# A change to a kernel

A Trainium2 kernel in raw Bass. Each change is traced through the code before it is run; then its result is given, and at the end why.

## The inputs

From the reference program:

~~~python
kernel_name = 'mk_macaron_d1_jaxref_r8_0481f6'
_drawn_inputs = setup_inputs
def setup_inputs(seed: int=0):
    np.random.seed(seed)
    _w = jnp.asarray
    def _L0_attn_setup():
        import jax, jax.numpy as jnp
        import numpy as np
        key = jax.random.key(seed)
        ks = jax.random.split(key, 6)
        B_, S, D, N = (8, 512, 128, 16)
        return {'x': jax.random.normal(ks[0], (B_, S, D), dtype=jnp.float32), 'A': jax.random.normal(ks[1], (N, N), dtype=jnp.float32), 'B': jax.random.normal(ks[2], (D, N), dtype=jnp.float32), 'C': jax.random.normal(ks[3], (N, D), dtype=jnp.float32), 'W_out': jax.random.normal(ks[4], (D, D), dtype=jnp.float32) * 0.02, 'b_out': jax.random.normal(ks[5], (D,), dtype=jnp.float32) * 0.02}
    _L0_attn_in = _L0_attn_setup()
    def _L0_ffn_setup():
        import jax, jax.numpy as jnp
        import numpy as np
        D_IN, D_HID = (128, 512)
        def _ternary(key, shape):
            return jax.random.randint(key, shape, -1, 2).astype(jnp.float32)
        def _tlin(x, w, s):
            return jnp.einsum('bsi,oi->bso', x, w) * s
        key = jax.random.key(seed)
        ks = jax.random.split(key, 12)
        inv = lambda fan: 1.0 / np.sqrt(fan).astype(np.float32)
        return {'x': jax.random.normal(ks[0], (4, 256, D_IN), dtype=jnp.float32), 'w1_w': _ternary(ks[1], (D_HID, D_IN)), 'w1_s': jax.random.uniform(ks[2], (D_HID,), dtype=jnp.float32) * inv(D_IN), 'w2_w': _ternary(ks[3], (D_HID, D_IN)), 'w2_s': jax.random.uniform(ks[4], (D_HID,), dtype=jnp.float32) * inv(D_IN), 'h1_w': _ternary(ks[5], (D_HID, D_HID)), 'h1_s': jax.random.uniform(ks[6], (D_HID,), dtype=jnp.float32) * inv(D_HID), 'h2_w': _ternary(ks[7], (D_HID, D_HID)), 'h2_s': jax.random.uniform(ks[8], (D_HID,), dtype=jnp.float32) * inv(D_HID), 'w3_w': _ternary(ks[9], (D_IN, D_HID)), 'w3_s': jax.random.uniform(ks[10], (D_IN,), dtype=jnp.float32) * inv(D_HID)}
    _L0_ffn_in = _L0_ffn_setup()
    _d = {'L0_attn_x': _L0_attn_in['x'], 'L0_attn_A': _L0_attn_in['A'], 'L0_attn_B': _L0_attn_in['B'], 'L0_attn_C': _L0_attn_in['C'], 'L0_attn_W_out': _L0_attn_in['W_out'], 'L0_attn_b_out': _L0_attn_in['b_out'], 'L0_ffn_w1_w': _L0_ffn_in['w1_w'], 'L0_ffn_w1_s': _L0_ffn_in['w1_s'], 'L0_ffn_w2_w': _L0_ffn_in['w2_w'], 'L0_ffn_w2_s': _L0_ffn_in['w2_s'], 'L0_ffn_h1_w': _L0_ffn_in['h1_w'], 'L0_ffn_h1_s': _L0_ffn_in['h1_s'], 'L0_ffn_h2_w': _L0_ffn_in['h2_w'], 'L0_ffn_h2_s': _L0_ffn_in['h2_s'], 'L0_ffn_w3_w': _L0_ffn_in['w3_w'], 'L0_ffn_w3_s': _L0_ffn_in['w3_s']}
    _x0 = _d['L0_attn_x']
    _d['L0_attn_x'] = jax.random.normal(jax.random.fold_in(jax.random.key(seed), 1), (8, 512, 128), dtype=_x0.dtype)
    del _x0
    return _d
def setup_inputs(seed=0):
    import zlib
    import numpy as np
    out = dict(_drawn_inputs(seed))
    spreads = {}
    factors = {}
    for name, (base, spread) in spreads.items():
        noise = np.random.default_rng([zlib.crc32(name.encode()), seed]).standard_normal(out[name].shape)
        drawn = base * np.exp(spread * noise) if base else spread * noise
        out[name] = jnp.asarray(drawn.astype(out[name].dtype))
    for name, factor in factors.items():
        out[name] = (out[name] * factor).astype(out[name].dtype)
    return out
~~~

## The kernel

This version passes the check below. Parts that the changes do not touch are left out, as marked.

~~~python
from contextlib import ExitStack
import concourse.bass as bass
from concourse import mybir
F32 = mybir.dt.float32
F32R = mybir.dt.float32r
I32 = mybir.dt.int32
U16 = mybir.dt.uint16
ALU = mybir.AluOpType
ACT = mybir.ActivationFunctionType
P = 128
SEQS = 8
LENGTH = 512
STATES = 16
HALVES = 2
SEQH = SEQS // HALVES
# ... lines 16 to 18 left out
CHUNKS = 8
CSTEPS = STEPS // CHUNKS
SCOLS = SEQH * BLOCKS
HCOLS = CSTEPS * SCOLS
N = HALVES * HCOLS
FIRST = 3
SKIP = 1
FIRST_PASS = CHUNKS - FIRST - SKIP
HID = 512
KT = HID // P
# ... lines 29 to 34 stand in the diff
    engine.wait_ge(sem, value)
def build(nc, xT, xtok, w1T, w2T, h1T, h2T, w3T, scales, Ablk, Brep, CTrep, WoutT, ident_d, mask_d, outT):
    with ExitStack() as ctx:
        def sb(name, shape, dt=F32):
            return ctx.enter_context(nc.sbuf_tensor(name, shape, dt))
        def bank(name):
            return ctx.enter_context(nc.psum_tensor(name, [P, N], F32))
        def sem(name):
            return ctx.enter_context(nc.semaphore(name))
# ... lines 44 to 67 left out
        x1c = sb("x1c", [P, N])
        outb = sb("outb", [P, N])
        xnt_f = sb("xnt_f", [P, N])
        xnt_m = sb("xnt_m", [P, N])
        xn2 = sb("xn2", [P, N])
        xb_all = sb("xb_all", [P, CHUNKS * HCOLS])
# ... lines 74 to 77 left out
        s12h = sb("s12h", [P, KT])
        s3h = sb("s3h", [P, 1])
        ident = sb("ident", [P, P])
        mask = sb("mask", [P, 6])
        ones = sb("ones", [P, 1])
# ... lines 83 to 88 stand in the diff
        cw_mix = sb("cw_mix", [P, HALVES, P], F32R)
        part_hi = sb("part_hi", [P, 2, P], F32R)
        part_lo = sb("part_lo", [P, 2, P])
        part_own = sb("part_own", [P, 3, P])
        xt_all = x2_all
        st_f = sb("st_f", [P, QT, 6])
        st_m = sb("st_m", [P, QT, 6])
        mv_f = sb("mv_f", [P, QT, 2])
        mv_m = sb("mv_m", [P, QT, 2])
        ve_f = sb("ve_f", [P, QT])
        ve_m = sb("ve_m", [P, QT])
        rs_f = sb("rs_f", [P, QT])
        rs_m = sb("rs_m", [P, QT])
        nmean = sb("nmean", [P, QT])
        nbias = sb("nbias", [P, QT])
        spare = sb("spare", [P, 1])
        spare_act = sb("spare_act", [P, 1])
        mhalf = sb("mhalf", [P, QT])
        epsc = sb("epsc", [P, QT])
        h = sb("h", [P, HCOLS], F32R)
# ... lines 109 to 115 left out
        MI = bank("MI")
        SC = bank("SC")
        B2 = [F[2], F[0], F[1], F[3]]
        B1 = [(F[4], F[2]), (F[0], F[1]), (F[4], F[2]), (F[1], F[3])]
        B1_START = [(F[4], MI), (SC, FR), (F[1], F[3]), (F[4], MI)]
        B1_NEXT = [(F[4], MI), (SC, FR), (F[4], MI), (SC, F[0])]
# ... lines 122 to 124 left out
        B3_LAST = [SC, FR, F[4], F[0]]
# ... lines 126 to 131 left out
        ld_scan = sem("ld_scan")
# ... lines 133 to 154 left out
        rstd = {k: sem(f"rstd_{k}") for k in "fm"}
        normed = {k: sem(f"normed_{k}") for k in "fm"}
        feat = {k: sem(f"feat_{k}") for k in "fm"}
# ... lines 158 to 164 left out
        th_r = sem("th_r")
        u_r = sem("u_r")
# ... lines 167 to 173 left out
        y2_lo_pool = sem("y2_lo_pool")
        l3_mm = sem("l3_mm")
        y3_hi_r = sem("y3_hi_r")
        y3_lo_dve = sem("y3_lo_dve")
        y3_lo_pool = sem("y3_lo_pool")
# ... lines 179 to 184 stand in the diff
        step_mm = sem("step_mm")
        step_t = sem("step_t")
        step_h = sem("step_h")
        ends_r = sem("ends_r")
        h_ne_r = sem("h_ne_r")
# ... lines 190 to 208 left out
        def l1_banks(g, m, late=False):
            if late:
                return B1_LATE[m]
            if isinstance(g, int) and g <= 1:
                return (B1_START if g == 0 else B1_NEXT)[m]
# ... lines 214 to 219 stand in the diff
            return t.rearrange("p (s b) -> p s b", s=SEQH)
        def slot(c):
            return (c - FIRST) % CHUNKS if isinstance(c, int) else c - FIRST
        @block.tensor
        def _(pe):
            def split_mm(out, layer, k, m, hi, lo, first, last, gen, high=True):
                pairs = ([(w_hi, hi), (w_hi, lo)] if high else []) + ([(w_lo, hi), (w_lo, lo)] if gen else [])
                for i, (w, y) in enumerate(pairs):
                    mm = nc.tensor.matmul(out, wtile(w, layer, k, m), y, start=first and i == 0,
                                          stop=last and i == len(pairs) - 1)
                return mm
            def middle_tokens(mid, att):
                pe.wait_ge(l4_out, mid + 1)
                wait(pe, x2_r, att)
                for q in range(QT):
                    mm = nc.tensor.transpose(MI[:, q * P:(q + 1) * P], x1c[:, q * P:(q + 1) * P], ident[:, :])
                mm.then_inc(tok["m"], 1)
            def front_tokens(g):
                pe.wait_ge(x2_r, g + 1 - CHUNKS)
                wait(pe, xn_lo_r, g)
                wait(pe, y1_r, 4 * g - 2)
                wait(pe, y3_hi_r, 4 * g - 6)
                for q in range(QT):
# ... lines 243 to 249 stand in the diff
                    wait(pe, y3_hi_r, 4 * g - 6)
                for q in range(QT):
                    mm = nc.tensor.transpose(bankt[:, q * P:(q + 1) * P], src[:, q * P:(q + 1) * P], ident[:, :])
                mm.then_inc(feat[kind], 1)
            def layer1(g, m, gen, late=False):
                if m == 0:
                    pe.wait_ge(xn_lo_r, g + 1)
                if isinstance(g, int) and g == 0:
                    if m == 3:
                        pe.wait_ge(y1_r, 1)
                elif isinstance(g, int) and g == 1:
# ... lines 261 to 263 left out
                elif late:
                    if m == 0:
                        wait(pe, y3_hi_r, 4 * g)
                    if m == 2:
                        wait(pe, l4_out, g)
# ... lines 269 to 283 left out
            def layer2(g, m, gen, beside=lambda k: None, ks=range(KT)):
                if m == 0 and ks[0] == 0:
                    if isinstance(g, int) and g == 1:
# ... lines 287 to 291 left out
                if m == 2:
                    wait(pe, l4_out, g)
                for k in ks:
# ... lines 295 to 300 left out
                    mm = split_mm(B2[m][:, :], 2, k, m, y1_hi[:, k, :], y1_lo[:, k, :], k == 0, k == KT - 1, gen)
                    if k == KT - 1:
                        mm.then_inc(l2_mm, 1)
                    beside(k)
            def layer3(g, m, gen, beside=lambda k: None):
                if m == 2:
                    pe.wait_ge(u_r, 4 * g + 7)
                for k in range(KT):
# ... lines 309 to 312 left out
                    mm = split_mm(B3[m][:, :], 3, k, m, y2_hi[:, k, :], y2_lo[:, k, :], k == 0, k == KT - 1, gen)
                    if k == KT - 1:
                        mm.then_inc(l3_mm, 1)
                    beside(k)
            def layer4(g, gen):
                if isinstance(g, int) and g == 0:
                    pe.wait_ge(y3_hi_r, 3)
                else:
                    pe.wait_ge(u_r, 4 * g + 8)
                for k in range(KT):
# ... lines 323 to 327 left out
                    mm = split_mm(B4[:, :], 4, k, 0, y3_hi[:, k, :], y3_lo[:, k, :], k == 0, k == KT - 1, gen)
                mm.then_inc(l4_mm, 1)
            def last_layer3(g, ms, ks, gen):
                for m in ms:
                    for k in ks:
                        if m == 0:
                            pe.wait_ge(y2_lo_pool if k % 2 == 0 else y2_lo_dve, 2 * g + k // 2 + 1)
                        mm = split_mm(B3_LAST[m][:, :], 3, k, m, y2_hi[:, k, :], y2_lo[:, k, :], k == 0, k == KT - 1, gen)
                    if ks[-1] == KT - 1:
                        mm.then_inc(l3_mm, 1)
            def last_layer4(g, r, gen):
                def part(half, ks):
                    cut = slice(half * HCOLS, (half + 1) * HCOLS)
                    for k in ks:
                        mm = split_mm(B4_LAST[half][:, cut], 4, k, 0, y3_hi[:, k, cut], y3_lo[:, k, cut], k == 0, k == KT - 1, gen)
                    return mm
# ... lines 344 to 348 left out
                        pe.wait_ge(y3_lo_dve, (KT - 1) * g + k)
                    part(0, [k])
                    part(1, [k])
                pe.wait_ge(y3_lo_half, r + 1)
# ... lines 353 to 366 stand in the diff
                        pe.wait_ge(mixed, 3)
                    pe.wait_ge(sc_set, n + 1 + SKIP)
                wait(pe, step_h, n * CSTEPS + t)
                if t == 0:
                    states = h_first[:, :] if isinstance(c, int) and c == 0 else h[:, span(CSTEPS - 1)]
                else:
                    states = h[:, span(t - 1)]
                nc.tensor.matmul(SC[:, span(t)], a_mix[:, :], states, start=False, stop=True,
                                 skip_group_check=True).then_inc(step_mm, 1)
            def attention(gb, c):
                pe.wait_ge(step_h, (gb + FIRST_PASS + 1) * CSTEPS)
                wait(pe, x2_r, gb)
                for half in range(HALVES):
                    mm = nc.tensor.matmul(MI[:, half * HCOLS:(half + 1) * HCOLS], cw_mix[:, half, :], h[:, :],
                                          start=True, stop=True)
                mm.then_inc(att_mm, 1)
            def early_turn(g, gen, mid, scan):
                def step(t):
                    if scan is not None:
                        scan_step(scan[0], scan[1], t)
                if isinstance(g, int) and g == 1:
                    layer2(g, 0, gen, ks=range(2))
                    pe.wait_ge(y3_hi_r, KT)
                    layer2(g, 3, gen, ks=range(2))
                    layer2(g, 0, gen, ks=[2])
                    layer4(g - 1, gen)
                    layer2(g, 0, gen, ks=[KT - 1])
                else:
# ... lines 395 to 400 stand in the diff
                step(2)
                layer2(g, 3, gen, ks=range(2, KT) if isinstance(g, int) and g == 1 else range(KT))
                step(3)
# ... lines 404 to 410 stand in the diff
                layer3(g, 1, gen)
                step(6)
                layer3(g, 2, gen)
                step(7)
# ... lines 415 to 422 stand in the diff
                    nc.tensor.matmul(SC[:, :], y3_lo[:, 0, 0:P], y3_lo[:, 0, :], start=True, stop=True)
            def first_layer1():
                out = l1_banks(0, 0)
                w = [[wtile(part, layer, 0, 0) for part in (w_hi, w_lo)] for layer in (0, 1)]
# ... lines 427 to 434 left out
                for b in range(2):
                    nc.tensor.matmul(out[b][:, :], w[b][0], xn_lo[:, :], start=False, stop=False)
                    mm = nc.tensor.matmul(out[b][:, :], w[b][1], xn_lo[:, :], start=False, stop=True)
                mm.then_inc(l1_mm, 1)
# ... lines 439 to 449 left out
            def first_layer3(y, gen, *pairs):
                for k, m in pairs:
                    w = wtile(w_hi, 3, k, m)
                    low = y is y2_lo
                    mm = nc.tensor.matmul(B3_FIRST[m][:, :], w, y[:, k, :], start=k == 0 and not low,
                                          stop=k == KT - 1 and low and not gen)
                    if gen:
                        mm = nc.tensor.matmul(B3_FIRST[m][:, :], wtile(w_lo, 3, k, m), y[:, k, :], start=False,
                                              stop=k == KT - 1 and low)
                return mm
            def first_turn(gen):
# ... lines 461 to 500 left out
                to_features("f", xnt_f, FR, 2)
            def middle_turn(g, gen, c):
                mid = g - 1
# ... lines 504 to 518 left out
                middle_tokens(mid, c)
                layer2(g, 2, gen, lambda k: first_pass(3 + k // 2) if k % 2 else None)
                if c > 0:
                    to_features("f", xnt_f, FR, g + 1)
# ... lines 523 to 526 left out
                to_features("m", xnt_m, MI, mid)
                if c == 0:
                    pe.wait_ge(ends_r, 1)
                layer3(g, 0, gen, lambda k: x_times_b(mid) if k == 1 else step(0) if k == KT - 1 else None)
# ... lines 531 to 537 left out
            def last_turn(g, r, gen):
# ... lines 539 to 543 left out
                if isinstance(r, int):
# ... lines 545 to 548 left out
            def turn(k, g, gen, att, scan, joined=True):
                def step(t):
                    if scan is not None:
                        scan_step(scan[0], scan[1], t)
                def opening(i):
                    if att is not None and i == 1:
# ... lines 555 to 565 left out
                to_features("f", xnt_f, FR, g + 1)
# ... lines 567 to 580 left out
            def round_(r, gen):
                gb = r * CHUNKS
                n = gb + FIRST_PASS
                if isinstance(r, int):
                    middle_turn(CHUNKS, gen, 2)
                else:
# ... lines 587 to 593 left out
                    to_features("f", xnt_f, FR, gb + CHUNKS)
# ... lines 595 to 599 left out
                with pe.Fori(2, CHUNKS - 2) as k:
                    turn(k, gb + k + CHUNKS, gen, (gb + k + 1, k + 1), (n + k + 2, k + 2))
                turn(CHUNKS - 2, gb + 2 * CHUNKS - 2, gen, (gb + CHUNKS - 1, CHUNKS - 1), None)
                if isinstance(r, int):
                    pe.wait_ge(h_nes_r, 1)
                    nc.tensor.matmul(MI[0:1, 0:1], h_nes[:, :], ones[:, :], start=True, stop=True).then_inc(agree_mm, 1)
                last_turn(gb + 2 * CHUNKS - 1, r, gen)
            def first_round(gen):
# ... lines 608 to 610 left out
                early_turn(3, gen, 2, (0, FIRST + SKIP))
                with pe.Fori(4, FIRST_PASS + SKIP + 1) as k:
                    early_turn(k, gen, k - 1, (k - 2 - SKIP, k - 2 + FIRST))
# ... lines 614 to 616 left out
            def more_rounds(gen):
                with pe.Fori(1, ROUNDS) as r:
# ... lines 619 to 623 left out
            for q in range(QT):
                if q < QT - 1:
                    pe.wait_ge(normed_first, q + 1)
                else:
                    pe.wait_ge(normed["f"], 1)
                bankt = FR if q < QT // 2 else F[1]
                mm = nc.tensor.transpose(bankt[:, q * P:(q + 1) * P], xnt_f[:, q * P:(q + 1) * P], ident[:, :])
                if q == QT // 2 - 1:
                    mm.then_inc(feat_first, 1)
            mm.then_inc(feat["f"], 1)
# ... lines 634 to 641 left out
            pe.wait_ge(u_r, 2)
            nc.tensor.matmul(SC[:, 0:P], ct[:, :], wout[:, :], start=True, stop=True).then_inc(cw_mm, 1)
            pe.wait_ge(y1_r, 2)
            to_features("f", xnt_f, FR, 1)
# ... lines 646 to 650 left out
            nc.tensor.matmul(SC[0:1, 0:1], ne_sum[:, :], ones[:, :], start=True, stop=True).then_inc(gen_mm, 1)
# ... lines 652 to 666 left out
        def _(dve):
            def statistics(kind, g, tile, st, mv):
                for q in range(QT):
                    i = nc.vector.bn_stats(st[:, q, :], tile[:, q * P:(q + 1) * P])
                i.then_inc(bns[kind], 1)
                dve.wait_ge(bns[kind], g + 1)
                nc.vector.memset(spare[:, :], 0.0)
                for q in range(QT):
                    i = nc.vector.bn_aggr(mv[:, q, :], st[:, q, :])
                i.then_inc(var[kind], 1)
            def first_stats(g):
                if isinstance(g, int) and g == 1:
# ... lines 679 to 685 left out
            def mean_negated(g):
                dve.wait_ge(var["f"], g + 1)
                wait(dve, nbias_r, turned(g))
                nc.vector.tensor_scalar(nmean[:, :], mv_f[:, :, 0], -1.0, None, ALU.mult).then_inc(nmean_r, 1)
            def middle_stats(mid):
                dve.wait_ge(tok["m"], mid + 1)
# ... lines 692 to 702 stand in the diff
            def gate(g, m, late=False):
                dve.wait_ge(th_r, 4 * g + m + 1)
                wait(dve, y1_r, 4 * g + m - 1)
                nc.vector.scalar_tensor_tensor(out=u[:, m % 2, :], in0=th[:, m % 2, :], scalar=1.0,
                                               in1=l1_banks(g, m, late)[0][:, :],
                                               op0=ALU.add, op1=ALU.mult).then_inc(u_r, 1)
            def gated(g, m, late=False):
                dve.wait_ge(u_r, 4 * g + m + 1)
# ... lines 711 to 714 left out
                nc.vector.scalar_tensor_tensor(out=y1[:, m, :], in0=l1_banks(g, m, late)[1][:, :],
                                               scalar=s12h[:, m:m + 1], in1=u[:, m % 2, :],
                                               op0=ALU.mult, op1=ALU.mult).then_inc(y1_r, 1)
# ... lines 718 to 724 left out
            def low1(g):
                dve.wait_ge(y1_hi_r[KT - 1], g + 1)
                nc.vector.tensor_tensor(y1_lo[:, KT - 1, :], y1[:, KT - 1, :], y1_hi[:, KT - 1, :].bitcast(F32),
                                        ALU.subtract).then_inc(y1_lo_last, 1)
            def low(g, k, hi_r, y, y_hi, y_lo, out_sem):
                dve.wait_ge(hi_r, 4 * g + k + 1)
                nc.vector.tensor_tensor(y_lo[:, k, :], y[:, k, :], y_hi[:, k, :].bitcast(F32), ALU.subtract).then_inc(out_sem, 1)
            def layer4(phase, g, c):
                dve.wait_ge(l4_mm, g + 1)
                if phase == 0:
# ... lines 735 to 740 stand in the diff
                    dve.wait_ge(x2_saved, 16 * (gb + 1))
                    wait(dve, out_sem, 16 * gb)
                    res, dst = cols(x2_all, c), outb[:, :]
                nc.vector.scalar_tensor_tensor(out=dst, in0=B4[:, :], scalar=s3h[:, :], in1=res,
                                               op0=ALU.mult, op1=ALU.add).then_inc(l4_out, 1)
            def scan_low(n, t):
                dve.wait_ge(step_t, n * CSTEPS + t + 1)
                nc.vector.tensor_tensor(h[0:64, span(t)], SC[0:64, span(CSTEPS + t)], h[0:64, span(t)].bitcast(F32),
                                        ALU.subtract).then_inc(step_h, 1)
            def attention(gb, c):
# ... lines 751 to 753 left out
                dve.wait_ge(x1_saved, 16 * min(slot(c) + 1, CHUNKS) if isinstance(c, int) else 16 * CHUNKS)
                nc.vector.scalar_tensor_tensor(out=lnin[:, :], in0=MI[:, :], scalar=sc[:, 4 * KT + 1:4 * KT + 2],
# ... lines 756 to 760 left out
            def mix_parts(i):
                if i == 0:
                    dve.wait_ge(parts, 1)
                    dve.wait_ge(cw_ready, 2)
# ... lines 765 to 770 stand in the diff
                                            ALU.mult).then_inc(parts, 1)
            def mix(i):
                dve.wait_ge(parts, 6)
                out = (a_mix[:, :], cw_mix[:, 0, :], cw_mix[:, 1, :])[i]
                nc.vector.scalar_tensor_tensor(out=out, in0=part_lo[:, min(i, 1), :], scalar=mask[:, 2 * i + 1:2 * i + 2],
                                               in1=part_own[:, i, :], op0=ALU.mult, op1=ALU.add).then_inc(mixed, 1)
# ... lines 777 to 789 left out
                gated(g + 1, KT - 1)
                y1_high(g + 1, KT - 1)
                low(g, 3, y3_hi_r, y23, y3_hi, y3_lo, y3_lo_dve)
            def early_turn(g, mid, scan):
# ... lines 794 to 804 stand in the diff
                xn_low(g + 1)
                layer4(0, g - 1, g - 1)
                step(0)
                first_stats(g + 2)
                mean_negated(g + 2)
                middle_stats(mid)
# ... lines 811 to 817 stand in the diff
                if isinstance(g, int) and g == 1:
                    first_gates(g + 1, lambda t: last_low2() if t == 4 else None, (4, None, None, None))
                else:
                    last_low2()
                    first_gates(g + 1, step, (4, None, 5, None))
                step(6)
                low(g, 1, y3_hi_r, y23, y3_hi, y3_lo, y3_lo_dve)
                step(7)
# ... lines 826 to 831 stand in the diff
                    if c == 0:
                        scan_low(FIRST_PASS - 1, t)
                def step(t):
                    if t is not None:
                        scan_low(FIRST_PASS + c, t)
                if c == 0:
# ... lines 838 to 843 left out
                    middle_stats(mid)
# ... lines 845 to 849 left out
                    normalise("m", mid, MI, mv_m, rs_m, xnt_m)
                    first_pass(7)
                    restart(0)
                else:
# ... lines 854 to 857 left out
                    normalise("f", g + 1, FR, mv_f, rs_f, xnt_f)
                    middle_stats(mid)
                    low(g, 1, y2_hi_r, y23, y2_hi, y2_lo, y2_lo_dve)
                    xn_low(g + 1)
                    normalise("m", mid, MI, mv_m, rs_m, xnt_m)
# ... lines 863 to 873 left out
            def turn(k, g, att, scan, joined=True):
                def step(t):
                    if scan is not None and t is not None:
                        scan_low(scan, t)
                if att is not None:
# ... lines 879 to 885 left out
                normalise("f", g + 1, FR, mv_f, rs_f, xnt_f)
# ... lines 887 to 903 left out
            def last_results(g, r):
                low(g, 1, y3_hi_r, y23, y3_hi, y3_lo, y3_lo_dve)
                low(g, 2, y3_hi_r, y23, y3_hi, y3_lo, y3_lo_dve)
                last_low(slice(0, HCOLS), y3_hi_half, r + 1, y3_lo_half)
                last_low(slice(HCOLS, N), y3_hi_r, 4 * g + 4, y3_lo_dve)
# ... lines 909 to 913 left out
                last_layer4(1, l4_out)
            def last_low(part, ready, value, out_sem):
                dve.wait_ge(ready, value)
                nc.vector.tensor_tensor(y3_lo[:, KT - 1, part], y23[:, KT - 1, part], y3_hi[:, KT - 1, part].bitcast(F32),
                                        ALU.subtract).then_inc(out_sem, 1)
            def last_layer4(half, out_sem):
                cut = slice(half * HCOLS, (half + 1) * HCOLS)
                nc.vector.scalar_tensor_tensor(out=outb[:, cut], in0=B4_LAST[half][:, cut], scalar=s3h[:, :],
                                               in1=cols(x2_all, CHUNKS - 1)[:, cut], op0=ALU.mult, op1=ALU.add).then_inc(out_sem, 1)
# ... lines 923 to 933 left out
            for q in range(QT):
# ... lines 935 to 940 left out
            for q in range(QT):
# ... lines 942 to 944 left out
            nc.vector.tensor_scalar(s1h[:, :], sc[:, 0:KT], 0.5, None, ALU.mult).then_inc(set_up, 1)
            nc.vector.tensor_scalar(s3h[:, :], sc[:, 4 * KT:4 * KT + 1], 0.5, None, ALU.mult).then_inc(set_up, 1)
            dve.wait_ge(set_up, 3)
            nc.vector.tensor_tensor(s12h[:, :], s1h[:, :], sc[:, KT:2 * KT], ALU.mult).then_inc(set_up, 1)
            dve.wait_ge(set_up, 4)
            count(0)
            dve.wait_ge(rstd["f"], 1)
            for q in range(QT):
                nc.vector.tensor_scalar(xnt_f[:, q * P:(q + 1) * P], cols(xt_all, 0)[:, q * P:(q + 1) * P], mv_f[:, q, 0:1],
                                        rs_f[:, q:q + 1], ALU.subtract, ALU.mult).then_inc(normed_first if q < QT - 1 else normed["f"], 1)
            count(1)
            dve.wait_ge(xn_hi_r, 1)
            nc.vector.tensor_tensor(xn_lo[:, 0:N // 2], FR[:, 0:N // 2], xn_hi[:, 0:N // 2].bitcast(F32), ALU.subtract)
            nc.vector.tensor_tensor(xn_lo[:, N // 2:N], F[1][:, N // 2:N], xn_hi[:, N // 2:N].bitcast(F32),
                                    ALU.subtract).then_inc(xn_lo_r, 1)
# ... lines 960 to 975 left out
            nc.vector.tensor_scalar(general[:, :], SC[0:1, 0:1], 0.0, None, ALU.is_gt).then_inc(gen_ready, 1)
            first_stats(2)
            normalise("f", 2, cols(xt_all, 2), mv_f, rs_f, xnt_f)
# ... lines 979 to 989 left out
            nc.vector.tensor_tensor(y1_lo[:, 2, :], y1[:, 2, :], y1_hi[:, 2, :].bitcast(F32), ALU.subtract).then_inc(y1_lo_r, 1)
# ... lines 991 to 997 left out
            with dve.Fori(4, FIRST_PASS + SKIP + 1) as k:
# ... lines 999 to 1001 left out
            def round_(r):
                gb = r * CHUNKS
                if isinstance(r, int):
                    middle_turn(CHUNKS, 2)
                else:
# ... lines 1007 to 1012 left out
                    normalise("f", gb + CHUNKS, FR, mv_f, rs_f, xnt_f)
# ... lines 1014 to 1021 left out
                with dve.Fori(2, CHUNKS - 2) as k:
                    turn(k, gb + k + CHUNKS, (gb + k + 1, k + 1), gb + FIRST_PASS + k + 2)
                if isinstance(r, int):
# ... lines 1025 to 1032 left out
                if isinstance(r, int):
                    dve.wait_ge(agree_mm, 1)
                    nc.vector.tensor_scalar(again[:, :], MI[0:1, 0:1], 0.0, None, ALU.is_gt).then_inc(again_r, 1)
# ... lines 1036 to 1040 left out
            with dve.If_ne(need, 0):
                last_results(2 * CHUNKS - 1, 0)
                with dve.Fori(1, ROUNDS) as r:
# ... lines 1044 to 1048 left out
        def _(act):
            def front(g):
                act.wait_ge(feat["f"], g + 1)
                wait(act, l1_mm, 4 * g)
                nc.scalar.copy(xn_hi[:, :], FR[:, :]).then_inc(xn_hi_r, 1)
            def layer1(g, m, late=False):
                act.wait_ge(l1_mm, 4 * g + m + 1)
                wait(act, u_r, 4 * g + m - 1)
# ... lines 1057 to 1068 left out
            def gelu(g, m, mm, bankt, s, y_hi, y_read, next_mm, hi_r, between):
                act.wait_ge(mm, 4 * g + m + 1)
# ... lines 1071 to 1074 left out
                nc.scalar.activation(y_hi[:, m, :], bankt[:, :], ACT.Gelu, scale=s).then_inc(hi_r, 1)
            def gelu2(g, m, between=lambda: None):
                gelu(g, m, l2_mm, B2[m], sc[:, 2 * KT + m:2 * KT + m + 1], y2_hi,
                     (y3_lo_pool, g) if m == 0 else (y3_lo_dve, (KT - 1) * (g - 1) + m), (l3_mm, 4 * g), y2_hi_r, between)
            def gelu3(g, m, between=lambda: None, banks=B3):
# ... lines 1080 to 1093 stand in the diff
                act.wait_ge(step_h, n * CSTEPS)
                nc.scalar.copy(SC[:, 0:HCOLS], cols(xb_all, c, HCOLS)).then_inc(sc_set, 1)
            def normalise(g, between=lambda: None):
                act.wait_ge(nbias_r, turned(g) + 1)
                wait(act, feat["f"], g)
                for q in range(QT):
                    if q == QT // 2:
                        between()
                    i = nc.scalar.activation(xnt_f[:, q * P:(q + 1) * P], cols(xt_all, g)[:, q * P:(q + 1) * P],
                                             ACT.Identity, bias=nbias[:, q:q + 1], scale=rs_f[:, q:q + 1])
                i.then_inc(normed["f"], 1)
            def early_turn(g, mid, scan):
                def step(t):
                    if scan is not None:
                        scan_step(scan, t)
# ... lines 1109 to 1111 left out
                if isinstance(g, int) and g == 1:
                    gelu2(g, 2)
                    gelu2(g, 3)
                else:
                    normalise(g + 2, lambda: step(2))
                    gelu2(g, 2)
                    step(3)
                    gelu2(g, 3)
                layer1(g + 1, 0)
                layer1(g + 1, 1)
# ... lines 1122 to 1128 stand in the diff
                step(6)
                gelu3(g, 1)
                y1_high(g + 1, 2)
                step(7)
                gelu3(g, 2)
# ... lines 1134 to 1140 stand in the diff
            def middle_turn(g, c):
                mid = g - 1
                def first_pass(t):
                    if c == 0:
                        scan_step(FIRST_PASS - 1, t)
# ... lines 1146 to 1158 left out
                middle_copy(mid)
                keep_xb(mid)
# ... lines 1161 to 1172 left out
            def turn(g, scan):
                def step(t):
                    if scan is not None:
                        scan_step(scan[0], t)
                if scan is not None:
                    inject(scan[0], scan[1])
# ... lines 1179 to 1199 left out
            def last_turn(g, r):
                for m in range(KT):
                    gelu2(g, m)
                if isinstance(r, int):
# ... lines 1204 to 1211 left out
                for part, ready in ((slice(0, HCOLS), y3_hi_half), (slice(HCOLS, N), y3_hi_r)):
# ... lines 1213 to 1227 left out
            act.dma_start(a_raw[:, :], Ablk).then_inc(ld_scan, 16)
            act.dma_start(b_rep[:, :], Brep).then_inc(ld_scan, 16)
            act.dma_start(mask[:, :], mask_d).then_inc(ld_scan, 16)
# ... lines 1231 to 1236 left out
            act.wait_ge(feat["f"], 1)
# ... lines 1238 to 1248 left out
            normalise(1, beside_normalisation)
# ... lines 1250 to 1252 left out
            nc.scalar.copy(cw_rep[:, :], SC[:, 0:P]).then_inc(cw_ready, 1)
            nc.scalar.copy(part_hi[:, 1, :], SC[:, 0:P]).then_inc(cw_ready, 1)
# ... lines 1255 to 1276 left out
            act.wait_ge(ld_scan, 48)
# ... lines 1278 to 1281 left out
            with act.Fori(4, FIRST_PASS + SKIP + 1) as k:
# ... lines 1283 to 1285 left out
            def round_(r):
                gb = r * CHUNKS
                n = gb + FIRST_PASS
                if isinstance(r, int):
# ... lines 1290 to 1301 left out
                with act.Fori(1, CHUNKS - 2) as k:
# ... lines 1303 to 1307 left out
            with act.If_ne(need, 0):
                with act.Fori(1, ROUNDS) as r:
                    round_(r)
        @block.gpsimd
        def _(pool):
            def inverse_std(kind, g, mv, ve, rs):
# ... lines 1314 to 1320 stand in the diff
                wait(pool, l2_mm, 4 * g)
                pool.tensor_tensor(y1_lo[:, m, :], y1[:, m, :], y1_hi[:, m, :].bitcast(F32),
                                   ALU.subtract).then_inc(y1_lo_r if m < KT - 1 else y1_lo_last, 1)
            def low(g, k, hi_r, per, y, y_hi, y_lo, out_sem, free):
                pool.wait_ge(hi_r, 4 * g + k + 1)
                wait(pool, *free)
                pool.tensor_tensor(y_lo[:, k, :], y[:, k, :], y_hi[:, k, :].bitcast(F32), ALU.subtract).then_inc(out_sem, 1)
# ... lines 1328 to 1330 left out
            def bias(g):
                pool.wait_ge(rstd["f"], g + 1)
                pool.wait_ge(nmean_r, turned(g) + 1)
                wait(pool, normed["f"], g)
                pool.tensor_tensor(nbias[:, :], nmean[:, :], rs_f[:, :], ALU.mult).then_inc(nbias_r, 1)
            def early_turn(g, mid):
                inverse_std("f", g + 2, mv_f, ve_f, rs_f)
                bias(g + 2)
                inverse_std("m", mid, mv_m, ve_m, rs_m)
                rest(g, True)
            def middle_turn(g, c):
                if c > 0:
                    inverse_std("f", g + 1, mv_f, ve_f, rs_f)
                inverse_std("m", g - 1, mv_m, ve_m, rs_m)
                rest(g, True)
            def turn(k, g):
                last = isinstance(k, int) and k == CHUNKS - 1
# ... lines 1348 to 1350 left out
            def rest(g, nxt):
                low(g, 0, y2_hi_r, 2, y23, y2_hi, y2_lo, y2_lo_pool, (l3_mm, 4 * g))
                low(g, 2, y2_hi_r, 2, y23, y2_hi, y2_lo, y2_lo_pool, (l3_mm, 4 * g))
                if nxt:
                    layer1(g + 1, range(1))
# ... lines 1356 to 1361 stand in the diff
            pool.wait_ge(ld_w[0], 16)
            pool.wait_ge(ld_w[1], 16)
            pool.wait_ge(w_hi_ready, 2)
            for half in range(2):
                part = [w[:, 0:WOFF[2]].rearrange("p (l n) -> p l n", l=2)[:, :, half * HID // 2:(half + 1) * HID // 2]
                        for w in (w_lo, w_raw, w_hi)]
                pool.tensor_tensor(part[0], part[1], part[2].bitcast(F32), ALU.subtract).then_inc(w_lo1_ready, 1)
# ... lines 1369 to 1373 left out
            with pool.If(is_general != 0):
                pool.wait_ge(w_hi_ready, len(PIECES) - 1)
                pool.wait_ge(w3_hi_ready, 1)
                pool.tensor_tensor(w_lo[:, WOFF[2]:], w_raw[:, WOFF[2]:], w_hi[:, WOFF[2]:].bitcast(F32),
                                   ALU.subtract).then_inc(w_lo_ready, 1)
# ... lines 1379 to 1386 left out
            with pool.Fori(3, FIRST_PASS + SKIP + 1) as k:
# ... lines 1388 to 1390 left out
            def round_(r):
                gb = r * CHUNKS
                if isinstance(r, int):
# ... lines 1394 to 1399 left out
                with pool.Fori(2, CHUNKS - 2) as k:
# ... lines 1401 to 1406 left out
            with pool.If(need != 0):
                with pool.Fori(1, ROUNDS) as r:
                    round_(r)
        @block.sync
        def _(sp):
            for i in range(2):
                sp.dma_start(xt_all[:, i * N // 2:(i + 1) * N // 2], xtok[:, i * N // 2:(i + 1) * N // 2]).then_inc(ld_x0[i], 16)
            for i, (w, lo, hi) in enumerate(((w1T, 0, HID), (w2T, 0, HID), (h1T, 0, HALF), (h1T, HALF, 2 * HALF),
                                             (h2T, 0, HALF), (h2T, HALF, 2 * HALF), (w3T, 0, KT * P))):
                if i == 2:
                    sp.dma_start(cols(xt_all, 1), xtok[:, N:2 * N]).then_inc(ld_x1, 16)
                off, width = PIECES[i]
                sp.dma_start(w_raw[:, off:off + width], w[:, lo:hi]).then_inc(ld_w[i], 16)
            sp.dma_start(xt_all[:, 2 * N:], xtok[:, 2 * N:]).then_inc(ld_x, 16)
            sp.dma_start(x_all[:, :], xT).then_inc(ld_xall, 16)
# ... lines 1422 to 1429 stand in the diff
                    sp.wait_ge(x2_r, gb + c + 1)
                    sp.dma_start(cols(x2_all, c), lnin[:, :]).then_inc(x2_saved, 16)
                    if isinstance(r, int):
                        save_x1(CHUNKS - 2 + c)
                with sp.Fori(0, CHUNKS - 2) as k:
                    sp.wait_ge(x2_r, gb + k + 3)
                    sp.dma_start(cols(x2_all, k + 2), lnin[:, :]).then_inc(x2_saved, 16)
                    sp.wait_ge(l4_out, gb + k + CHUNKS + 1)
                    sp.dma_start(outT[:, bass.ds(k * N, N)], outb[:, :]).then_inc(out_sem, 16)
                k = CHUNKS - 2
                sp.wait_ge(l4_out, gb + k + CHUNKS + 1)
                sp.dma_start(outT[:, k * N:(k + 1) * N], outb[:, :]).then_inc(out_sem, 16)
                k = CHUNKS - 1
                if isinstance(r, int):
                    sp.wait_ge(again_r, 1)
                    sp.reg_load(need, again[0:1, 0:1])
                sp.wait_ge(l4_out_half, r + 1)
                sp.dma_start(outT[:, k * N:k * N + HCOLS], outb[:, 0:HCOLS]).then_inc(out_half, 16)
                sp.wait_ge(l4_out, gb + k + CHUNKS + 1)
                sp.dma_start(outT[:, k * N + HCOLS:(k + 1) * N], outb[:, HCOLS:N]).then_inc(out_sem, 16)
            need = sp.alloc_register("need_sp")
            round_(0)
            with sp.If_ne(need, 0):
                with sp.Fori(1, ROUNDS) as r:
                    round_(r)
                sp.wait_ge(out_sem, 16 * CHUNKS * ROUNDS)
                sp.wait_ge(out_half, 16 * ROUNDS)
            with sp.If_eq(need, 0):
                sp.wait_ge(out_sem, 16 * CHUNKS)
                sp.wait_ge(out_half, 16)
def kernel(**inputs):
# ... lines 1461 to 1467 left out
    x = np.roll(v["attn_x"].reshape(HALVES, SEQH, BLOCKS, CHUNKS, CSTEPS, P), -FIRST, axis=3).transpose(3, 0, 4, 1, 2, 5)
    ablk = np.zeros((2, HALVES, 2, STATES, 2, HALVES, 2, STATES), np.float32)
    for half in range(HALVES):
        ablk[:, half, :, :, :, half, :, :] = v["attn_A"].T[:, None, None, :]
    own = np.kron(np.eye(2), np.ones((STATES, 1)))
    half_own = [np.kron(np.ones((2, 1)), np.kron(np.eye(HALVES)[:, half:half + 1], own)) for half in range(HALVES)]
    arrays = {
        "xT": np.ascontiguousarray(x.transpose(5, 0, 1, 2, 3, 4)).reshape(P, -1),
        "xtok": np.ascontiguousarray(x.reshape(CHUNKS, QT, P, P).transpose(2, 0, 1, 3)).reshape(P, -1),
# ... lines 1477 to 1485 left out
        "mask": np.concatenate([np.tile(own, (2 * HALVES, 1))] + half_own, axis=1).astype(np.float32),
    }
    nc = _bacc.Bacc("TRN2", target_bir_lowering=False, num_devices=1)
    args = [nc.dram_tensor(f"in_{n}", a.shape, _mybir.dt.from_np(a.dtype), kind="ExternalInput").ap()
            for n, a in arrays.items()]
    out = nc.dram_tensor("out", (P, CHUNKS * N), F32, kind="ExternalOutput").ap()
    build(nc, *args, out)
    r = _run(nc, [{f"in_{n}": a for n, a in arrays.items()}], core_ids=[0])
    o = np.asarray(r.results[0]["out"]).reshape(P, CHUNKS, HALVES, CSTEPS, SEQH, BLOCKS)
    return np.ascontiguousarray(o.transpose(2, 4, 5, 1, 3, 0)).reshape(SEQS, LENGTH, P)
~~~

## The check

Each version is built for the chip and then run in the instruction-level simulator with its race detector on. The run must end, and the outputs must be finite and agree with the reference within bounds. A version can fail by a data race, a semaphore race, a deadlock, NaN or inf, wrong values, a read of memory that it has not written, or a refusal by the build. The simulator fills memory that was never written with NaN and refuses most reads of bytes that still belong to an earlier tile.

## Change 1, to the kernel above

~~~diff
--- before.py
+++ after.py
@@ -29,6 +29,7 @@
 QT = N // P
 EPS = 1e-5
 WARM = 19
+SCALED = CHUNKS - FIRST
 def wait(engine, sem, value):
     if isinstance(value, int) and value <= 0:
         return
@@ -83,6 +84,10 @@
         a_raw = sb("a_raw", [P, P])
         a_mix = sb("a_mix", [P, P], F32R)
         b_rep = sb("b_rep", [P, 2 * STATES])
+        b_cent = sb("b_cent", [P, 2 * STATES])
+        averages = sb("averages", [P, P])
+        rs_row = nc.dram_tensor("rs_row", (QT, P), F32)
+        rs_rep = sb("rs_rep", [P, HCOLS])
         ct = sb("ct", [P, P])
         wout = sb("wout", [P, P])
         cw_rep = sb("cw_rep", [P, P])
@@ -179,6 +184,12 @@
         l4_mm = sem("l4_mm")
         l4_out = sem("l4_out")
         x1_saved = sem("x1_saved")
+        av_set = sem("av_set")
+        b_mean_mm = sem("b_mean_mm")
+        b_cent_r = sem("b_cent_r")
+        rs_saved = sem("rs_saved")
+        rs_spread = sem("rs_spread")
+        xb_scaled = sem("xb_scaled")
         xn2_r = sem("xn2_r")
         xb_mm = sem("xb_mm")
         sc_set = sem("sc_set")
@@ -214,6 +225,8 @@
             return B1[m]
         def turned(g):
             return 0 if isinstance(g, int) and g <= 1 else g - 2
+        def through_t(kind, g):
+            return g if kind == "f" else g - SCALED
         def span(t):
             return slice(t * SCOLS, (t + 1) * SCOLS)
         def by_seq(t):
@@ -243,7 +256,7 @@
                     mm = nc.tensor.transpose(FR[:, q * P:(q + 1) * P], lnin[:, q * P:(q + 1) * P], ident[:, :])
                 mm.then_inc(tok["f"], 1)
             def to_features(kind, src, bankt, g):
-                pe.wait_ge(normed[kind], g + 1)
+                pe.wait_ge(normed[kind], through_t(kind, g) + 1)
                 if kind == "f" and not (isinstance(g, int) and g <= 1):
                     wait(pe, xn_lo_r, g)
                     wait(pe, y1_r, 4 * g - 2)
@@ -353,14 +366,24 @@
                 part(0, [KT - 1]).then_inc(l4_mm_half, 1)
                 pe.wait_ge(y3_lo_dve, (KT - 1) * (g + 1))
                 part(1, [KT - 1]).then_inc(l4_mm, 1)
-            def x_times_b(c):
-                pe.wait_ge(xn2_r, c + 1)
+            def x_times_b(c, scaled=False):
+                if scaled:
+                    pe.wait_ge(l4_out, c + 1)
+                    wait(pe, sc_set, c)
+                else:
+                    pe.wait_ge(xn2_r, c - SCALED + 1)
                 wait(pe, step_h, (c - SKIP) * CSTEPS)
+                b, src = (b_cent, x1c) if scaled else (b_rep, xn2)
                 for j in range(2 * HALVES):
                     half = j % HALVES
-                    mm = nc.tensor.matmul(SC[j * 2 * STATES:(j + 1) * 2 * STATES, 0:HCOLS], b_rep[:, :],
-                                          xn2[:, half * HCOLS:(half + 1) * HCOLS], start=True, stop=True)
+                    mm = nc.tensor.matmul(SC[j * 2 * STATES:(j + 1) * 2 * STATES, 0:HCOLS], b[:, :],
+                                          src[:, half * HCOLS:(half + 1) * HCOLS], start=True, stop=True)
                 mm.then_inc(xb_mm, 1)
+            def b_mean():
+                pe.wait_ge(ld_scan, 48)
+                pe.wait_ge(av_set, 1)
+                pe.wait_ge(u_r, 8)
+                nc.tensor.matmul(SC[:, 0:2 * STATES], averages[:, :], b_rep[:, :], start=True, stop=True).then_inc(b_mean_mm, 1)
             def scan_step(n, c, t):
                 if t == 0:
                     if isinstance(n, int) and n == 0:
@@ -395,6 +418,8 @@
                     layer2(g, 0, gen, lambda k: layer4(g - 1, gen) if k == 2 else None)
                 step(0)
                 layer2(g, 1, gen)
+                if isinstance(g, int) and g == 1:
+                    b_mean()
                 middle_tokens(mid, 0)
                 step(1)
                 layer2(g, 2, gen)
@@ -404,7 +429,6 @@
                 layer1(g + 1, 0, gen)
                 layer1(g + 1, 1, gen)
                 step(4)
-                to_features("m", xnt_m, MI, mid)
                 layer3(g, 0, gen)
                 step(5)
                 layer1(g + 1, 2, gen)
@@ -415,8 +439,8 @@
                 layer1(g + 1, 3, gen)
                 layer3(g, 3, gen)
                 if isinstance(mid, int) and mid == 0:
-                    pe.wait_ge(ld_scan, 48)
-                x_times_b(mid)
+                    pe.wait_ge(b_cent_r, 1)
+                x_times_b(mid, True)
                 to_features("f", xnt_f, FR, g + 2)
             def zeros(n):
                 for _ in range(n):
@@ -692,11 +716,15 @@
                 statistics("m", mid, MI, st_m, mv_m)
             def normalise(kind, g, bankt, mv, rs, out):
                 dve.wait_ge(rstd[kind], g + 1)
-                wait(dve, feat[kind], g)
+                wait(dve, feat[kind], through_t(kind, g))
                 for q in range(QT):
                     i = nc.vector.tensor_scalar(out[:, q * P:(q + 1) * P], bankt[:, q * P:(q + 1) * P],
                                                 mv[:, q, 0:1], rs[:, q:q + 1], ALU.subtract, ALU.mult)
                 i.then_inc(normed[kind], 1)
+            def scale_xb(c):
+                dve.wait_ge(xb_mm, c + 1)
+                dve.wait_ge(rs_spread, 64 * (c + 1))
+                nc.vector.tensor_tensor(SC[:, 0:HCOLS], SC[:, 0:HCOLS], rs_rep[:, :], ALU.mult).then_inc(xb_scaled, 1)
             def xn_low(g):
                 dve.wait_ge(xn_hi_r, g + 1)
                 nc.vector.tensor_tensor(xn_lo[:, :], FR[:, :], xn_hi[:, :].bitcast(F32), ALU.subtract).then_inc(xn_lo_r, 1)
@@ -735,6 +763,7 @@
                     dve.wait_ge(ld_xall, 16)
                     wait(dve, x1_saved, 16 * g)
                     wait(dve, tok["m"], g)
+                    wait(dve, xb_mm, min(g, SCALED) if isinstance(g, int) else g)
                     res, dst = cols(x_all, c), x1c[:, :]
                 else:
                     gb = g - CHUNKS
@@ -765,6 +794,8 @@
                     for i, raw in enumerate((a_raw, cw_rep)):
                         nc.vector.tensor_tensor(part_lo[:, i, :], raw[:, :], part_hi[:, i, :].bitcast(F32), ALU.subtract).then_inc(parts, 1)
                     return
+                dve.wait_ge(b_mean_mm, 1)
+                nc.vector.tensor_tensor(b_cent[:, :], b_rep[:, :], SC[:, 0:2 * STATES], ALU.subtract).then_inc(b_cent_r, 1)
                 dve.wait_ge(ld_scan, 48)
                 for i in range(3):
                     nc.vector.tensor_scalar(part_own[:, i, :], part_hi[:, min(i, 1), :].bitcast(F32), mask[:, 2 * i:2 * i + 1], None,
@@ -794,11 +825,11 @@
                 def step(t):
                     if scan is not None and t is not None:
                         scan_low(scan, t)
-                    if scan is None and t in (0, 1):
+                    if isinstance(g, int) and g == 1 and t in (0, 1):
                         mix_parts(t)
-                    if scan is None and t == 6:
+                    if isinstance(g, int) and g == 1 and t == 6:
                         mix(0)
-                    if scan is None and t == 7:
+                    if isinstance(g, int) and g == 1 and t == 7:
                         mix(1)
                         mix(2)
                 low1(g)
@@ -811,7 +842,6 @@
                 step(1)
                 low(g, 1, y2_hi_r, y23, y2_hi, y2_lo, y2_lo_dve)
                 step(2)
-                normalise("m", mid, MI, mv_m, rs_m, xnt_m)
                 step(3)
                 def last_low2():
                     low(g, 3, y2_hi_r, y23, y2_hi, y2_lo, y2_lo_dve)
@@ -826,6 +856,7 @@
                 low(g, 2, y3_hi_r, y23, y3_hi, y3_lo, y3_lo_dve)
                 gate(g + 1, KT - 1)
                 end_turn(g)
+                scale_xb(mid)
             def middle_turn(g, c):
                 mid = g - 1
                 def first_pass(t):
@@ -1080,14 +1111,17 @@
                 gelu(g, m, l3_mm, banks[m], sc[:, 3 * KT + m:3 * KT + m + 1], y3_hi,
                      (y2_lo_pool if m % 2 == 0 else y2_lo_dve, 2 * g + m // 2 + 1), (l4_mm, g), y3_hi_r, between)
             def middle_copy(c):
-                act.wait_ge(feat["m"], c + 1)
+                act.wait_ge(feat["m"], c - SCALED + 1)
                 nc.scalar.copy(xn2[:, :], MI[:, :]).then_inc(xn2_r, 1)
             def scan_step(n, t):
                 act.wait_ge(step_mm, n * CSTEPS + t + 1)
                 nc.scalar.activation(h[:, span(t)], SC[:, span(t)], ACT.Tanh)
                 nc.scalar.activation(SC[0:64, span(CSTEPS + t)], SC[0:64, span(t)], ACT.Tanh).then_inc(step_t, 1)
-            def keep_xb(c):
-                act.wait_ge(xb_mm, c + 1)
+            def keep_xb(c, scaled=False):
+                if scaled:
+                    act.wait_ge(xb_scaled, c + 1)
+                else:
+                    act.wait_ge(xb_mm, c + 1)
                 place = (c + FIRST) % CHUNKS if isinstance(c, int) else c + FIRST
                 nc.scalar.copy(cols(xb_all, place, HCOLS), SC[:, 0:HCOLS]).then_inc(sc_set, 1)
             def inject(n, c):
@@ -1122,7 +1156,6 @@
                 if isinstance(g, int) and g == 1:
                     normalise(g + 2)
                 step(4)
-                middle_copy(mid)
                 step(5)
                 gelu3(g, 0, lambda: layer1(g + 1, 2))
                 y1_high(g + 1, 1)
@@ -1134,7 +1167,7 @@
                 layer1(g + 1, 3)
                 gelu3(g, 3)
                 front(g + 2)
-                keep_xb(mid)
+                keep_xb(mid, True)
             def first_and_gate(g, step):
                 step(1)
                 layer1(g + 1, 2)
@@ -1314,7 +1347,10 @@
                 pool.wait_ge(var[kind], g + 1)
                 pool.tensor_tensor(ve[:, :], mv[:, :, 1], epsc[:, :], ALU.add).then_inc(veps[kind], 1)
                 pool.wait_ge(veps[kind], g + 1)
-                wait(pool, normed[kind], g)
+                if kind == "f" or isinstance(g, int) and g > SCALED:
+                    wait(pool, normed[kind], through_t(kind, g))
+                if kind == "m":
+                    wait(pool, rs_saved, 16 * (min(g, SCALED) if isinstance(g, int) else g))
                 pool.tensor_tensor(rs[:, :], ve[:, :], mhalf[:, :], ALU.pow).then_inc(rstd[kind], 1)
             def low1(g, m):
                 pool.wait_ge(y1_hi_r[m], g + 1)
@@ -1356,6 +1392,7 @@
                 low(g, 0, y3_hi_r, 2, y23, y3_hi, y3_lo, y3_lo_pool, (l4_mm, g))
                 if nxt:
                     layer1(g + 1, range(1, KT - 1))
+            pool.memset(averages[:, :], 1.0 / P).then_inc(av_set, 1)
             pool.wait_ge(set_up, 1)
             inverse_std("f", 0, mv_f, ve_f, rs_f)
             pool.wait_ge(normed["f"], 1)
@@ -1422,8 +1459,18 @@
             def save_x1(k):
                 sp.wait_ge(l4_out, k + 1)
                 sp.dma_start(cols(x_all, k), x1c[:, :]).then_inc(x1_saved, 16)
-            with sp.Fori(0, CHUNKS - 2) as k:
+            with sp.Fori(0, SCALED) as k:
                 save_x1(k)
+                sp.wait_ge(rstd["m"], k + 1)
+                with nc.allow_non_contiguous_dma(reason="a column of four values a partition"):
+                    sp.dma_start(rs_row.rearrange("q p -> p q"), rs_m[:, :]).then_inc(rs_saved, 16)
+                sp.wait_ge(rs_saved, 16 * (k + 1))
+                wait(sp, xb_scaled, k)
+                for j in range(2 * HALVES):
+                    half = rs_row[(j % HALVES) * (QT // HALVES):(j % HALVES + 1) * (QT // HALVES), :]
+                    sp.dma_start(rs_rep[j * 2 * STATES:(j + 1) * 2 * STATES, :],
+                                 half.rearrange("q p -> (q p)").partition_broadcast(2 * STATES)).then_inc(rs_spread, 16)
+            save_x1(SCALED)
             def round_(r):
                 gb = r * CHUNKS
                 for c in range(2):
~~~

### Trace

1. The diff in order.
 - `SCALED = CHUNKS - FIRST` = 5.
 - New SBUF: `b_cent` (128 B a partition), `averages` (512 B), `rs_rep` (1 KiB). New DRAM: `rs_row`. Six new semaphores, and `through_t`.
 - PE: `to_features` count; `x_times_b(c, scaled)` reading `x1c`/`b_cent`; `b_mean` into `SC[:, 0:32]`; early turn loses `to_features("m")`.
 - DVE: `normalise` count, `scale_xb` in place on SC, `layer4` waits `xb_mm`, `mix_parts(1)` makes `b_cent`, mix moved to g == 1 only, early `normalise("m")` removed.
 - ACT: `middle_copy` count, `keep_xb` scaled, early `middle_copy` removed.
 - Pool: `inverse_std` waits changed, `averages` memset.
 - SP: loop of 5 saves, each with one store and four broadcasts of rs.

2. Counts. `FIRST_PASS` = 8-3-1 = 4, so the Fori(4, 6) gives early turns up to g=5, with mids 0..4: five scaled chunks. Middle turns g=6, 7, 8 have mids 5, 6, 7. `normalise("m", 5)` skips feat (value 0); `to_features` waits normed 1; `middle_copy(5)` waits feat 1; `x_times_b(5)` waits `xn2_r` 1. For mid 6 each is one higher, and `xnt_m` waits feat 1 before its rewrite. The shifted counts agree.

3. Algebra and layout. Averages of 1/128 times `b_rep` give the column mean of B on every partition, so `x1c` times (B − mean) equals (x − mean)·B, leaving only rs to multiply. Token q*128+p sits in `rs_m[p, q]`, hence `rs_row[q, p]`. `half` takes rows 0:2 or 2:4, flattened to 256 = HCOLS. SC rows 32j carry half j%2, and so does `rs_rep`. The values match.

4. Does `b_mean` overwrite a live SC? Early layer-1 users are `B1_START[1]`, `B1_NEXT[1]` and `B1_NEXT[3]`, each with SC as element 0, read by ACT's tanh and then by `gate`. `u_r` 8 is gate(1, 3), which waits `th_r`. PE at g=1 has also passed `y3_hi_r` ≥ 4. The next printed SC write on PE is `x_times_b(0, True)`, behind `b_cent_r` 1, so DVE has read the mean.

5. Can that handshake hang? PE issues `b_mean` before `middle_tokens(0)`; DVE waits `tok["m"]` in `middle_stats` before step(1) asks for `b_mean_mm`. `u_r` 8 is produced before early turn 1's later DVE work. `ld_scan` 48 needs only ACT's loads. DVE reads `b_rep` above its own `ld_scan` wait, but `b_mean_mm` already implies PE's wait on it. `averages` is ordered by `av_set`.

6. Mix moved to g == 1. parts: 1, then +2, then +3 = 6, which `mix` waits for. Steps 0, 1, 6 and 7 are all called at g=1. PE needs `mixed` 3 only at scan n=0 in turn 3. Running once suffices.

7. `x1c` is now read late by PE. Trip g=2: `layer4(0, 1, 1)` waits `x1_saved` 16, `tok["m"]` 1 and `xb_mm` 1, so `x_times_b(0)` has finished. At g-1=4 it waits `xb_mm` 4; for chunks 5 and 6, min gives 5. The matmul itself waits `l4_out` c+1. Overwrite is excluded.

8. SC through the scale. `x_times_b(1)` waits `sc_set` 1, so `keep_xb(0)` has read. DVE's `scale_xb(1)` waits `xb_mm` 2; ACT's keep waits `xb_scaled` 2; scan n=0 waits `sc_set` 2. Thus PE, DVE, ACT and PE take the bank in turn and do not collide. From c=2, `step_h` also covers the previous scan. The scan uses `start=False`: the Trainium skill (PSUM — Partial Sum Buffer) states that VectorE writes leave the written-bits alone and a matmul without `first_mm` adds where the bit is set. `x_times_b` set them on all four quadrants for columns 0:256, so the sum lands on scaled data.

9. Operand legality. `scale_xb` has one PSUM input, one SBUF input, and a 4-byte PSUM output on VectorE; `b_cent` has one PSUM input too. Pool's memset is SBUF. No engine rule is broken.

10. `rs_m` and `mv_m` after the removals. With early `normalise("m")` gone, could DVE rewrite `mv_m` while Pool reads it? `scale_xb(mid)` waits `rs_spread` 64(mid+1), which follows `rstd["m"]`, and precedes `middle_stats(mid+1)` on DVE. `rs_m` for mid waits `rs_saved` 16*mid; mid=5 waits 80; mid=6 waits normed 1. Closed.

11. The SP loop. k=0: save, `rstd["m"]` 1, store, `rs_saved` 16, four broadcasts to 64. k=1: can the store hit `rs_row` while k=0's broadcasts read it? `l4_out` 2 comes from DVE after `scale_xb(0)`, which waited `rs_spread` 64. Broadcasts of k=1 wait `xb_scaled` 1 before rewriting `rs_rep`. k=4 ends at `rs_spread` 320 after `xb_scaled` 4. The Trainium skill (DMA: Bandwidth & Descriptors) warns that a wait on a semaphore shared by DMAs in flight can be met early; here the wait takes the full total of all four, and the next group begins only after the scale, so partial counts cannot pass. Then `save_x1(5)`; chunks 6 and 7 stay in `round_`.

12. Cycle at turn end? DVE `scale_xb(mid)` needs `x_times_b(mid)`, which follows layer3(g, 3); that needs y2 and `u_r` 4g+7, issued earlier on DVE. The four low parts need only Pool's rstd, whose wait on `rs_saved` concerns the previous chunk. ACT's `front(g+2)` needs `to_features("f")`, which does not need the scale. No cycle appears.

13. MI after the removals: its early reader is now `statistics`; `middle_tokens(mid+1)` waits `l4_out` mid+2, behind it on DVE. Waits lost in PE before layer3(g, 0) were on normed m; `xn_lo_r` is still awaited by layer1(g+1, 0). Lines 309 to 312 and B3 are unprinted.

14. Space: growth is 1664 bytes; the full total cannot be formed since tiles are unprinted. The store's strided destination stands inside `allow_non_contiguous_dma`. Whether the DRAM handle takes `rearrange` directly is builder behaviour that no printed line shows.

15. Forecast: every new access has an ordering line. The riskiest is the in-place SC scale under an accumulating scan, closed by `xb_scaled`, then `sc_set` n+1+SKIP. Remaining doubt lies in SBUF space and the handle call; a pass is expected.

Verdict before the run: it passes the check (chance of passing: 80 in 100).

### Result

The version passed the check. It also gave the right result on a Trainium2 chip.

## Why change 1 passed

A near version failed with a data race:

~~~text
PsumBankConflict: PSUM bank conflict (core 0): Activation READ(SC) and the earlier PE WRITE(SC) both use PSUM bank 7, partitions 0-31, and nothing orders them: the earlier instruction is PE instruction #146 and engine Activation is only synchronized with PE instructions through #141.
Prior Instruction I-263 :  PE Matmult wait:S[av_set]>=1 out=[dt.float32@SC_set:[[512, 128], [1, 32]]] in=[dt.float32@b_rep_set:[[32, 128], [1, 32]], dt.float32@averages_set:[[128, 128], [1, 128]]] start_tensor_calc=True stop_tensor_calc=True tile_size=(128, 128) tile_position=(0, 0)  update:S[b_mean_mm]++1
[cut]
~~~

From that version to this one:

~~~diff
--- before.py
+++ after.py
@@ -370,4 +370,5 @@
                 if scaled:
                     pe.wait_ge(l4_out, c + 1)
+                    wait(pe, sc_set, c)
                 else:
                     pe.wait_ge(xn2_r, c - SCALED + 1)
@@ -382,4 +383,5 @@
                 pe.wait_ge(ld_scan, 48)
                 pe.wait_ge(av_set, 1)
+                pe.wait_ge(u_r, 8)
                 nc.tensor.matmul(SC[:, 0:2 * STATES], averages[:, :], b_rep[:, :], start=True, stop=True).then_inc(b_mean_mm, 1)
             def scan_step(n, c, t):
@@ -407,5 +409,4 @@
                         scan_step(scan[0], scan[1], t)
                 if isinstance(g, int) and g == 1:
-                    b_mean()
                     layer2(g, 0, gen, ks=range(2))
                     pe.wait_ge(y3_hi_r, KT)
@@ -418,4 +419,6 @@
                 step(0)
                 layer2(g, 1, gen)
+                if isinstance(g, int) and g == 1:
+                    b_mean()
                 middle_tokens(mid, 0)
                 step(1)
@@ -823,9 +826,9 @@
                     if scan is not None and t is not None:
                         scan_low(scan, t)
-                    if scan is None and t in (0, 1):
+                    if isinstance(g, int) and g == 1 and t in (0, 1):
                         mix_parts(t)
-                    if scan is None and t == 6:
+                    if isinstance(g, int) and g == 1 and t == 6:
                         mix(0)
-                    if scan is None and t == 7:
+                    if isinstance(g, int) and g == 1 and t == 7:
                         mix(1)
                         mix(2)
~~~

The new `b_mean` matmul could most easily have broken the kernel, because it writes `SC[:, 0:2 * STATES]` when the layer-1 result of g=1 may still be unread in that bank: `B1_NEXT[3]` is `(SC, F[0])`.

In the passing version, `pe.wait_ge(u_r, 8)` stands before it. `gate(1, 3)` raises `u_r` to 4·1+3+1 = 8; it reads SC itself and first waits `th_r` 8. So ACT's tanh, which supplies `th`, and DVE's gate have both finished with SC.

The near version lacked that wait and called `b_mean()` ahead of `layer2(g, 0, gen, ks=range(2))`. Its message names PE #146, a matmul on `averages` and `b_rep` that waits on `av_set` and updates `b_mean_mm`. It sets this against an Activation read of SC, with ACT synchronised with PE only through #141. That reader is likely layer 1's tanh for g=1, m=3; the message does not name it, and its ACT lines are left out.

The rule is from the message and the Trainium skill's PSUM page: two engines may not touch one bank and quadrant with nothing ordering them. On a chip the near version is not run.

Afterwards SC passes in turn through `xb_mm`, `xb_scaled` and `sc_set`, so the in-place scale is ordered too.

The trace in hindsight. Step 4 decided it: `u_r` 8 is gate(1, 3), which waits `th_r`, so both old readers of SC are done before `b_mean`. The near version's message confirms that this is the live hazard, though step 15 ranked the in-place scale as riskiest.

One sentence of step 12 is false as written: the low parts wait on their `hi_r` counts, not on Pool's `rstd`; it is SP's four broadcasts that follow `rstd["m"]`, through `rs_saved`. Its finding of no cycle stands.

Step 4's tanh read of SC and step 5's place for gate(1, 3) before early turn 1's later DVE work rest on left-out lines, as does step 2's call of middle turns 6 and 7. Step 14's doubts, SBUF space and `rs_row.rearrange` on the DRAM handle, are settled: the build accepted both. Step 13's unprinted `B3` is settled for the simulator's race check.

To carry over. When a new matmul borrows a PSUM bank that another phase still uses, find that bank's last readers on every engine and check that the matmul waits on a semaphore raised after all of them, here `u_r` 8 behind `th_r`.
